# Attention transposes of tiles 1 to 7 moved from the TensorE/PSUM path to DMA transposes on the sync queue, with the output projection and first-layernorm schedule shifted to match

A Trainium2 kernel in raw Bass for eight cores, reviewed for correctness before it was run.

## The reference

~~~python
import numpy as np
import jax
import jax.numpy as jnp
def _softmax(x, axis=-1):
    return jax.nn.softmax(x, axis=axis)
def _gelu(x):
    return jax.nn.gelu(x, approximate=True)
def _silu(x):
    return jax.nn.silu(x)
def _sigmoid(x):
    return jax.nn.sigmoid(x)
def _layernorm(x, axis=-1, eps=1e-5):
    m = jnp.mean(x, axis=axis, keepdims=True)
    v = jnp.var(x, axis=axis, keepdims=True)
    return (x - m) / jnp.sqrt(v + eps)
def _scatter_add(tgt, idx, src, axis=0):
    return tgt.at[idx].add(src)
def _segment_sum(src, seg, n):
    return jax.ops.segment_sum(src, seg, n)
kernel_name = 'mk_seq_postln_d1_jaxref_1024_c9778b'
def setup_inputs(seed: int = 0):
    np.random.seed(seed)
    _w = jnp.asarray
    def _L0_attn_setup():
        import jax, jax.numpy as jnp
        import numpy as np
        HEADS = 16
        DIM_HEAD = 64
        WINDOW = 128
        LOOK_BACKWARD = 1
        LOOK_FORWARD = 0
        THETA = 10000.0
        PAD_VALUE = -1
        def look_around(x, backward, forward, pad_value, axis):
            w = x.shape[axis]
            size = backward + forward + 1
            pads = [(0, 0)] * x.ndim
            pads[axis] = (backward, forward)
            p = jnp.pad(x, pads, constant_values=pad_value)
            segs = [jax.lax.slice_in_dim(p, s, s + w, axis=axis) for s in range(size)]
            return jnp.concatenate(segs, axis=axis + 1)
        def rotate_half(t):
            t1, t2 = jnp.split(t, 2, axis=-1)
            return jnp.concatenate([-t2, t1], axis=-1)
        key = jax.random.key(seed)
        k1, k2, k3 = jax.random.split(key, 3)
        dim = 1024
        x = jax.random.normal(k1, (4, 4096, dim), dtype=jnp.float32)
        W_qkv = jax.random.normal(k2, (dim, 3 * HEADS * DIM_HEAD), dtype=jnp.float32) * dim ** (-0.5)
        W_out = jax.random.normal(k3, (HEADS * DIM_HEAD, dim), dtype=jnp.float32) * (HEADS * DIM_HEAD) ** (-0.5)
        return {'x': x, 'W_qkv': W_qkv, 'W_out': W_out}
    _L0_attn_in = _L0_attn_setup()
    def _L0_ffn_setup():
        import jax, jax.numpy as jnp
        import numpy as np
        DIM = 1024
        HIDDEN = 3072
        SCALE = 1.0 / 127.0
        def _dequant(w_int, dtype):
            return w_int.astype(dtype) * jnp.asarray(SCALE, dtype)
        key = jax.random.key(seed)
        k_x, k_g, k_u, k_d = jax.random.split(key, 4)
        x = jax.random.normal(k_x, (4, 2048, DIM), dtype=jnp.float32)
        w_gate = jax.random.randint(k_g, (HIDDEN, DIM), -127, 128, dtype=jnp.int32)
        w_up = jax.random.randint(k_u, (HIDDEN, DIM), -127, 128, dtype=jnp.int32)
        w_down = jax.random.randint(k_d, (DIM, HIDDEN), -127, 128, dtype=jnp.int32)
        return {'x': x, 'w_gate': w_gate, 'w_up': w_up, 'w_down': w_down}
    _L0_ffn_in = _L0_ffn_setup()
    _d = {
        "L0_attn_x": _L0_attn_in["x"],
        "L0_attn_W_qkv": _L0_attn_in["W_qkv"],
        "L0_attn_W_out": _L0_attn_in["W_out"],
        "L0_ffn_w_gate": _L0_ffn_in["w_gate"],
        "L0_ffn_w_up": _L0_ffn_in["w_up"],
        "L0_ffn_w_down": _L0_ffn_in["w_down"],
    }
    _x0 = _d["L0_attn_x"]
    _d["L0_attn_x"] = jax.random.normal(jax.random.fold_in(jax.random.key(seed), 1), (16, 2048, 1024), dtype=_x0.dtype)
    del _x0
    return _d
def reference(L0_attn_x, L0_attn_W_qkv, L0_attn_W_out, L0_ffn_w_gate, L0_ffn_w_up, L0_ffn_w_down):
    def _L0_attn_ref(x, W_qkv, W_out):
        import jax, jax.numpy as jnp
        import numpy as np
        HEADS = 16
        DIM_HEAD = 64
        WINDOW = 128
        LOOK_BACKWARD = 1
        LOOK_FORWARD = 0
        THETA = 10000.0
        PAD_VALUE = -1
        def look_around(x, backward, forward, pad_value, axis):
            w = x.shape[axis]
            size = backward + forward + 1
            pads = [(0, 0)] * x.ndim
            pads[axis] = (backward, forward)
            p = jnp.pad(x, pads, constant_values=pad_value)
            segs = [jax.lax.slice_in_dim(p, s, s + w, axis=axis) for s in range(size)]
            return jnp.concatenate(segs, axis=axis + 1)
        def rotate_half(t):
            t1, t2 = jnp.split(t, 2, axis=-1)
            return jnp.concatenate([-t2, t1], axis=-1)
        b, n, dim = x.shape
        h, dh, ws = (HEADS, DIM_HEAD, WINDOW)
        w = n // ws
        j = ws * (LOOK_BACKWARD + LOOK_FORWARD + 1)
        qkv = x @ W_qkv
        q, k, v = jnp.split(qkv, 3, axis=-1)
        def to_bhwnd(t):
            return t.reshape(b, n, h, dh).transpose(0, 2, 1, 3).reshape(b, h, w, ws, dh)
        bq = to_bhwnd(q) * dh ** (-0.5)
        bk = look_around(to_bhwnd(k), LOOK_BACKWARD, LOOK_FORWARD, float(PAD_VALUE), axis=2)
        bv = look_around(to_bhwnd(v), LOOK_BACKWARD, LOOK_FORWARD, float(PAD_VALUE), axis=2)
        inv_freq = 1.0 / THETA ** (jnp.arange(0, dh, 2, dtype=jnp.float32) / dh)
        t_pos = jnp.arange(j, dtype=jnp.float32)
        freqs = t_pos[:, None] * inv_freq[None, :]
        freqs = jnp.concatenate([freqs, freqs], axis=-1)
        q_freqs = freqs[-ws:]
        bq = bq * jnp.cos(q_freqs) + rotate_half(bq) * jnp.sin(q_freqs)
        bk = bk * jnp.cos(freqs) + rotate_half(bk) * jnp.sin(freqs)
        sim = jnp.einsum('bhwid,bhwjd->bhwij', bq, bk)
        seq = jnp.arange(n).reshape(w, ws)
        bq_t = seq[:, :, None]
        bq_k = look_around(seq[None], LOOK_BACKWARD, LOOK_FORWARD, PAD_VALUE, axis=1)[0]
        bq_k = bq_k[:, None, :]
        pad_mask = bq_k == PAD_VALUE
        causal_mask = (bq_t < bq_k) | (bq_t > bq_k + ws * LOOK_BACKWARD)
        mask = causal_mask | pad_mask
        mask_value = -jnp.finfo(sim.dtype).max
        sim = jnp.where(mask, mask_value, sim)
        attn = jax.nn.softmax(sim, axis=-1)
        out = jnp.einsum('bhwij,bhwjd->bhwid', attn, bv)
        out = out.reshape(b, h, n, dh).transpose(0, 2, 1, 3).reshape(b, n, h * dh)
        return out @ W_out
    def _L0_ffn_ref(x, w_gate, w_up, w_down):
        import jax, jax.numpy as jnp
        import numpy as np
        DIM = 1024
        HIDDEN = 3072
        SCALE = 1.0 / 127.0
        def _dequant(w_int, dtype):
            return w_int.astype(dtype) * jnp.asarray(SCALE, dtype)
        wg = _dequant(w_gate, x.dtype)
        wu = _dequant(w_up, x.dtype)
        wd = _dequant(w_down, x.dtype)
        gate = jnp.einsum('bsd,hd->bsh', x, wg)
        up = jnp.einsum('bsd,hd->bsh', x, wu)
        h = jax.nn.silu(gate) * up
        return jnp.einsum('bsh,dh->bsd', h, wd)
    x = L0_attn_x
    x = _layernorm(x + _L0_attn_ref(x, L0_attn_W_qkv, L0_attn_W_out), axis=-1)
    x = _layernorm(x + _L0_ffn_ref(x, L0_ffn_w_gate, L0_ffn_w_up, L0_ffn_w_down), axis=-1)
    return x
~~~

## The kernel before

This version passed the check below.

Parts that the change does not touch are left out, as marked.

~~~python
import numpy as np
import ml_dtypes
import concourse.bass as bass
import concourse.mybir as mybir
from concourse.bass_utils import run_bass_kernel_spmd
from contextlib import ExitStack
F32 = mybir.dt.float32
F16 = mybir.dt.float16
BF16 = mybir.dt.bfloat16
I32 = mybir.dt.int32
AF = mybir.ActivationFunctionType
ALU = mybir.AluOpType
NCORES = 8
B, S, D = 16, 2048, 1024
H, DH, WS = 16, 64, 128
HID = 3072
SEQ_PER_CORE = B // NCORES
TOK = SEQ_PER_CORE * S
TILE = 512
NT = TOK // TILE
TPS = NT // SEQ_PER_CORE
WPT = TILE // WS
DC = D // 128
HC = HID // 128
NPAIR = 8
NQKV = 24
LEAD = 7
ORDER = [0, 1, 2, 16, 17, 18, 19] + list(range(3, 16)) + [20, 21, 22, 23]
PLACE = {g: k for k, g in enumerate(ORDER)}
SLOT = {(22 * k) // 16: ORDER[LEAD + k] for k in range(NQKV - LEAD)}
# ... lines 31 to 34 left out
FREE_1 = [2, 2, 7, 8, 9, 10, 13, 14]
THETA = 10000.0
ESHIFT = 5.0
EPS = 1e-5
QKV_BANK = [0, 1, 2, 3] + [(4, 6, 7, 5)[i % 4] for i in range(20)]
QKV_BANK_1 = [6, 7, 6, 7, 0, 4, 0, 4, 0, 4, 6, 7, 5, 4] + [(6, 7, 5, 4)[i % 4] for i in range(10)]
QK_BANK_0 = [4, 5, 6, 7, 4, 5, 6, 7] + [6, 7] * 4
V_BANKS_0 = [4, 5, 6, 7, 0, 1, 2, 3]
D_BANK = [6, 7, 6, 7, 6, 7, 6, 7]
O_BANK = [[7, 6], [7, 6], [7, 6], [6, 7]]
def bank_of(t, i):
    if t == 0:
        return QK_BANK_0[i]
    return QKV_BANK_1[i] if t == 1 else QKV_BANK[PLACE[i]]
def gu_bank(t, hc):
    if t == NT - 1 and hc >= 2:
        return 6 if hc == 2 else 2 * ((hc - 1) % 2)
    return 2 * (hc % 2)
def slot_of(t):
# ... lines 54 to 82 left out
def build_core_program():
    nc = bass.Bass("TRN2", target_bir_lowering=False)
    x_fm = nc.dram_tensor("x_fm", [SEQ_PER_CORE, D, S], F32, kind="ExternalInput").ap()
    x_tm = nc.dram_tensor("x_tm", [SEQ_PER_CORE, S, D], F32, kind="ExternalInput").ap()
    wqk_d = nc.dram_tensor("wqk_d", [16, 128, 1024], F32, kind="ExternalInput").ap()
    wv_d = nc.dram_tensor("wv_d", [8, 128, 1024], F32, kind="ExternalInput").ap()
    wo_d = nc.dram_tensor("wo_d", [8, 128, 1024], F32, kind="ExternalInput").ap()
    wgu_d = nc.dram_tensor("wgu_d", [HC, 128, 2048], I32, kind="ExternalInput").ap()
    wd_d = nc.dram_tensor("wd_d", [HC, 128, 1024], I32, kind="ExternalInput").ap()
    out_tm = nc.dram_tensor("out_tm", [SEQ_PER_CORE, S, D], F32, kind="ExternalOutput").ap()
    cst = {k: nc.inline_tensor(v, "c_" + k).ap() for k, v in _host_tables().items()}
    with ExitStack() as top:
        sb = lambda name, shape, dt: top.enter_context(nc.sbuf_tensor(name, shape, dt))
# ... lines 96 to 127 left out
        ps = lambda name, shape: top.enter_context(nc.psum_tensor(name, shape, F32))
        sc = ps("sc", [128, 2048])
        pvb = ps("pvb", [128, 1024])
        dn = ps("dn", [128, 1024])
        def bank(b):
            if b < 4:
                return sc[:, b * 512:(b + 1) * 512]
            if b < 6:
                return pvb[:, (b - 4) * 512:(b - 3) * 512]
            return dn[:, (b - 6) * 512:(b - 5) * 512]
        names = ["const", "tab", "ones", "x16a", "x16b", "x1", "wo", "wd", "xt0_ld2", "xt0_ld3",
                 "qk_mm", "v_mm", "s_mm", "pv_mm", "t_mm", "o_mm", "ty_mm", "g_mm", "u_mm", "d_mm",
                 "qk_ev", "v_ev", "exp", "t_ev", "ty_ev", "y_turn", "silu", "ln1", "rstd1", "ln2", "rstd2",
                 "rope_c", "rope_s", "rope", "mask", "rec", "nrm", "r1", "bn1", "ag1", "y", "h",
                 "r2", "bn2", "ag2", "fin", "carry"]
        names += [f"{n}{i}" for n in ("gu_ld", "qk_ld") for i in range(3)]
        names += [f"{n}{i}" for n in ("rot", "xt_ld", "out_st") for i in range(2)]
        names += [f"q0_ld{i}" for i in range(16)]
        names += [f"g0_ld{i}" for i in range(12)]
        names += [f"gx{i}" for i in range(6)]
        names += [f"rot0_{i}" for i in range(8)] + [f"wv{i}" for i in range(DC)]
        G = {n: top.enter_context(nc.semaphore("s_" + n)) for n in names}
        gu_ld = [G[f"gu_ld{i}"] for i in range(3)]
# ... lines 151 to 180 left out
        wd16 = wd.ap().bitcast(F16)
        attn0 = [wd16[:, (20 + i) * 1024:(21 + i) * 1024] for i in range(WPT)]
        pt_of = lambda t, u: wd16[:, (16 + u % 4) * 1024:(17 + u % 4) * 1024] if t == 0 and u % 4 >= 2 else pt[u % 2].ap()
        attn0_w = wd16[:, 20480:24576].rearrange("p (w c) -> p w c", w=WPT)
        x1_home = [qk[0], qk[1], qk[2], attn_tm]
        def x_of(t, dc):
            if t == 1:
                return x1_home[dc // 2][:, (dc % 2) * TILE:(dc % 2 + 1) * TILE]
            return x16[:, dc * TILE:(dc + 1) * TILE]
        gx_home = [x16.ap().bitcast(BF16)[:, i * 2048:(i + 1) * 2048] for i in range(2)]
        gx_home += [wv.ap().bitcast(BF16)[:, i * 2048:(i + 1) * 2048] for i in range(4)]
        xt0 = [gu[2].ap().bitcast(F16)[:, i * 1024:(i + 1) * 1024] for i in range(2)]
        k3 = k_sb.ap().rearrange("p (c n) -> p c n", c=DC)
        q3 = q_sb.ap().rearrange("p (c n) -> p c n", c=DC)
        y3 = y_fm.ap().rearrange("p (c n) -> p c n", c=DC)
        v4 = vhat.ap().rearrange("p (s h c) -> p s h c", s=5, h=H)
        pv3 = pvb.ap().rearrange("p (h c) -> p h c", h=8)
        tr16 = pvb.ap().bitcast(F16)[:, 0:1024]
        tr16_0 = [sc.ap().bitcast(F16)[:, 1024:2048], sc.ap().bitcast(F16)[:, 2048:3072]]
        trbf = pvb.ap().bitcast(BF16)[:, 1024:2048]
        trbf0 = sc.ap().bitcast(BF16)[:, 3072:4096]
        ty_bank = lambda t, w: trbf if t or w == 3 else trbf0
        ty_count = lambda t: 4 + t
        cosb = cs[:, 0:TILE].unsqueeze(1).broadcast_to([128, 2, TILE])
        sinb = cs[:, TILE:2 * TILE].unsqueeze(1).broadcast_to([128, 2, TILE])
        maskb = mask.ap().unsqueeze(1).broadcast_to([128, 4, 256])
        def ring(n):
            return n if n < 24 * (NT - 1) + 9 else n - 6
        def rows_of(t, w):
            c0 = (t % TPS) * TILE + w * 128
            return t // TPS, c0, c0 + 128
        def on_tensor(e):
            def qkv(t, i):
                dst = bank(bank_of(t, i))
                if i == 0 and t:
                    if t == 1:
# ... lines 217 to 220 left out
                if t > 1 and PLACE[i] in (5, 6):
                    e.wait_ge(G["r1"], 8 * (t - 1) + PLACE[i] + 2)
                if t == 0:
                    if i < 4:
                        e.wait_ge(G["v_ev"], i + 1)
                    else:
                        e.wait_ge(G["qk_ev"], i - 3 if i < 8 else i - 1)
                elif t == 1 and i < 14:
                    if i in (4, 5):
                        e.wait_ge(G["exp"] if i == 4 else G["nrm"], 15 if i == 4 else 8)
                    elif i < 10:
                        e.wait_ge(G["qk_ev"], 15 + i)
                    elif i < 12:
                        e.wait_ge(G["r1"], i - 3)
                    elif i == 12:
                        e.wait_ge(G["ty_ev"], 4)
                    else:
                        e.wait_ge(G["qk_ev"], 26)
                elif t == 1 or PLACE[i] >= 8:
                    last = i - 4 if t == 1 else ORDER[PLACE[i] - 4]
                    if last < 16:
                        e.wait_ge(G["qk_ev"], 16 * t + last + 1)
                    else:
                        e.wait_ge(G["v_ev"], 8 * t + last - 15)
                if i < 16:
                    if t < 2:
# ... lines 247 to 252 left out
                    for dc in range(DC):
                        mm = e.matmul(out=dst, lhsT=wt[:, dc * 128:(dc + 1) * 128],
                                      rhs=x_of(t, dc),
                                      start=(dc == 0), stop=(dc == DC - 1))
                    mm.then_inc(G["qk_mm"], 1)
                else:
                    w, half = (i - 16) // 2, i % 2
                    for dc in range(DC):
                        mm = e.matmul(out=dst, lhsT=x_of(t, dc)[:, w * 128:(w + 1) * 128],
                                      rhs=wv[:, dc * 1024 + half * 512:dc * 1024 + (half + 1) * 512],
                                      start=(dc == 0), stop=(dc == DC - 1))
                    mm.then_inc(G["v_mm"], 1)
            def first_values():
                for dc in range(DC):
# ... lines 267 to 271 left out
                    for b in V_BANKS_0:
# ... lines 273 to 276 left out
                        if dc == DC - 1:
                            mm.then_inc(G["v_mm"], 1)
            def scores(t, u):
                w, g = unit_of(t, u)
# ... lines 281 to 283 left out
                if t == 0 and u >= 2:
                    e.wait_ge(G["exp"], u - 1)
                if u < 2 and t:
                    e.wait_ge(G["h"], 24 * t - 1 + u)
                for pp in range(2):
                    c = 2 * g + pp
                    for blk in range(2):
                        if blk == 0 and w == 0 and t % TPS == 0:
                            continue
                        for sub in range(2):
# ... lines 294 to 296 left out
                            mm = e.matmul(out=sc[:, o0:o0 + 128],
                                          lhsT=k_sb[sub * 64:sub * 64 + 64, k0:k0 + 128],
                                          rhs=q_sb[sub * 64:sub * 64 + 64, q0:q0 + 128],
                                          start=True, stop=True)
                mm.then_inc(G["s_mm"], 1)
            def pv(t, p):
                e.wait_ge(G["mask"], 16 * t + 2 * p + 2)
                for u in (2 * p, 2 * p + 1):
                    w, g = unit_of(t, u)
                    for hh in range(4):
# ... lines 307 to 309 left out
                        for blk in range(2):
# ... lines 311 to 313 left out
                            mm = e.matmul(out=pvb[:, o0:o0 + 65],
                                          lhsT=pt_of(t, u)[:, pc + blk * 128:pc + (blk + 1) * 128],
                                          rhs=v4[:, w + blk, hd, :],
                                          start=(blk == 0 or only), stop=(blk == 1))
                mm.then_inc(G["pv_mm"], 1)
            def down(t, p, c0, c1):
                w, half = p // 2, p % 2
                if p == 0 and c0 == 0:
                    e.wait_ge(G["h"], 24 * (t + 1) - 4)
                    if t == 0:
                        e.wait_ge(G["wd"], 16 * HC)
                if p == 0 and c0 <= HC - 4 < c1:
                    late = True
                else:
                    late = False
                for hc in range(c0, c1):
                    if late and hc == HC - 4:
                        e.wait_ge(G["h"], 24 * (t + 1))
                    mm = e.matmul(out=bank(D_BANK[p]),
                                  lhsT=h_sb[:, hc * TILE + w * 128:hc * TILE + (w + 1) * 128],
                                  rhs=wd[:, hc * 1024 + half * 512:hc * 1024 + (half + 1) * 512],
                                  start=(hc == 0), stop=(hc == HC - 1))
                if c1 == HC:
                    mm.then_inc(G["d_mm"], 1)
            def d_bank_free(t, p):
                if t == NT:
                    if p >= 2:
                        e.wait_ge(G["r2"], 8 * (t - 1) + p - 1)
                    return
                if p == 2:
                    e.wait_ge(G["r2"], 8 * (t - 1) + 1)
                elif p >= 3:
                    e.wait_ge(G["r1"], 8 * t + p - 2)
            def transp(t, w):
                e.wait_ge(G["nrm"], 8 * t + 2 * w + 2 if t else 7 + w // 2)
                src = attn_tm if t else attn0[w]
                dst = tr16_0[w % 2] if t == 0 else tr16
                if t == 0 and w == 0:
                    e.wait_ge(G["exp"], 15)
                for dc in range(DC):
                    mm = e.transpose(out=dst[:, dc * 128:(dc + 1) * 128],
                                     in_=src[:, dc * 128:(dc + 1) * 128], identity=id16[:])
                mm.then_inc(G["t_mm"], 1)
            def outp(t, w):
                e.wait_ge(G["t_ev"], 4 * t + w + 1)
                if t == 0 and w == 0:
                    e.wait_ge(G["wo"], 16 * 8)
                for half in range(2):
                    if t == 0:
                        if w == 0:
                            e.wait_ge(G["qk_ev"], 20 - half)
                        else:
                            e.wait_ge(G["r1"], 2 * w - 1 + half if w < 3 else 6 - half)
                    elif w == 3 and half == 0:
                        e.wait_ge(G["r1"], 8 * t + 6)
                    elif t:
                        e.wait_ge(G["r2"], 8 * (t - 1) + (2 * w + 2 + half if w < 3 else 8))
                    for f in range(DC):
                        mm = e.matmul(out=bank(O_BANK[w][half]), lhsT=attn_fm[:, f * 128:(f + 1) * 128],
                                      rhs=wo[:, f * 1024 + half * 512:f * 1024 + (half + 1) * 512],
                                      start=(f == 0), stop=(f == DC - 1))
                    mm.then_inc(G["o_mm"], 1)
            def y_transp(t, w):
                e.wait_ge(G["y"], 4 * t + w + 1)
                if t == 0 and 0 < w < 3:
                    e.wait_ge(G["ty_ev"], w)
                dst = ty_bank(t, w)
                for dc in range(DC):
                    mm = e.transpose(out=dst[:, dc * 128:(dc + 1) * 128],
                                     in_=y_tm[:, w * 1024 + dc * 128:w * 1024 + (dc + 1) * 128],
                                     identity=idbf[:])
                mm.then_inc(G["ty_mm"], 1)
            def gate_up(t, hc, w0=0, w1=WPT):
                n = 24 * t + hc
                b0 = gu_bank(t, hc)
                if hc == 0 or w0:
                    if t:
                        e.wait_ge(G["y_turn"], 48 * t)
                    if w1 == WPT:
                        e.wait_ge(G["ty_ev"], ty_count(t))
                elif hc >= 2:
                    if t == NT - 1 and hc == 2:
                        e.wait_ge(G["r1"], 8 * t + 8)
                    else:
                        e.wait_ge(G["h"], n - 2 if t == NT - 1 and hc < 5 else n - 1)
                if n < 12:
                    wt = g0_home[n]
# ... lines 401 to 408 left out
                for part in range(2):
# ... lines 410 to 414 left out
                    if w1 == WPT:
                        mm.then_inc(G["g_mm"] if part == 0 else G["u_mm"], 1)
            e.wait_ge(G["const"], 16 * 4)
            first_values()
            for i in range(10):
                qkv(0, i)
            e.wait_ge(G["v_ev"], 8)
            for p in range(NPAIR):
                scores(0, 2 * p)
# ... lines 424 to 448 left out
            qkv(1, 11)
            for hc in range(HC):
                gate_up(0, hc)
                if hc in slot_of(0):
                    qkv(1, slot_of(0)[hc])
            for t in range(1, NT + 1):
                prev = t - 1
                if t == NT:
                    for p in range(NPAIR):
                        d_bank_free(t, p)
                        down(prev, p, 0, HC)
                    break
                e.wait_ge(G["v_ev"], 8 * (t + 1))
                e.wait_ge(G["rope"], 8 * (t + 1))
                for p in range(NPAIR):
                    if p:
                        if p >= 3 and p % 2 == 1:
                            e.wait_ge(G["t_ev"], 4 * t + (p - 3) // 2 + 1)
                        pv(t, p - 1)
                    scores(t, 2 * p)
                    if p == 0:
                        down(prev, 0, 0, HC // 2)
                        scores(t, 1)
                        down(prev, 0, HC // 2, HC)
                        continue
                    scores(t, 2 * p + 1)
                    if p % 2 == 0:
                        w = (p - 2) // 2
                        d_bank_free(t, p)
                        down(prev, p, 0, HC // 2)
                        transp(t, w)
                        down(prev, p, HC // 2, HC)
                        outp(t, w)
                    else:
                        d_bank_free(t, p)
                        if p == 7 and t == NT - 1:
                            down(prev, p, 0, 14)
                            continue
                        down(prev, p, 0, HC)
                pv(t, 7)
                if t == NT - 1:
                    down(prev, 7, 14, 19)
                    transp(t, 3)
                    down(prev, 7, 19, HC)
                    outp(t, 3)
                    gate_up(t, 0, 0, 3)
                    gate_up(t, 1, 0, 3)
                    y_transp(t, 3)
                    gate_up(t, 2, 0, 3)
                    for hc in range(3):
                        gate_up(t, hc, 3, 4)
                    for hc in range(3, HC):
                        gate_up(t, hc)
                    continue
# ... lines 503 to 515 left out
        def on_scalar(e):
            def qkv_out(t, i):
                src = bank(bank_of(t, i))
                if i < 16:
                    j = i // 2
                    e.wait_ge(G["qk_mm"], 16 * t + i + 1)
                    if i % 2 == 0 and t:
                        e.wait_ge(G["rope"], 8 * t + j - 1 if t > 1 else FREE_1[j])
                    e.copy(out=raw_of(t, j)[:, (i % 2) * 512:(i % 2 + 1) * 512], in_=src).then_inc(G["qk_ev"], 1)
                else:
                    w, half = (i - 16) // 2, i % 2
                    e.wait_ge(G["v_mm"], 8 * t + i - 15)
                    e.copy(out=v4[:, 1 + w, 8 * half:8 * half + 8, 0:64],
                           in_=src.rearrange("p (h c) -> p h c", h=8)).then_inc(G["v_ev"], 1)
            def exp(t, u):
                sb0 = (u % 2) * 1024
                e.wait_ge(G["s_mm"], 16 * t + u + 1)
                if unit_of(t, u)[0] == 0 and t % TPS == 0:
                    e.activation(out=pt_of(t, u).rearrange("p (x c) -> p x c", c=256)[:, :, 128:256],
                                 in_=sc[:, sb0:sb0 + 1024].rearrange("p (x c) -> p x c", c=256)[:, :, 128:256],
                                 func=AF.Exp, bias=consts[:, 0:1],
                                 scale=consts[:, 5:6]).then_inc(G["exp"], 1)
                else:
                    e.activation(out=pt_of(t, u), in_=sc[:, sb0:sb0 + 1024], func=AF.Exp,
                                 bias=consts[:, 0:1], scale=consts[:, 5:6]).then_inc(G["exp"], 1)
            def t_out(t, w):
                e.wait_ge(G["t_mm"], 4 * t + w + 1)
                e.copy(out=attn_fm[:], in_=tr16 if t else tr16_0[w % 2]).then_inc(G["t_ev"], 1)
            def ty_out(t, w):
                e.wait_ge(G["ty_mm"], ty_count(t) if w == 3 else w + 1)
                e.copy(out=y3[:, :, w * 128:(w + 1) * 128],
                       in_=ty_bank(t, w).rearrange("p (c n) -> p c n", c=DC)).then_inc(G["ty_ev"], 1)
            def rstd_1(t, w):
                n = 4 * t + w
                e.wait_ge(G["ag1"], n + 1)
                e.activation(out=rs1[:, 0:1], in_=ag1[:, 1:2], func=AF.Ln,
                             bias=consts[:, 3:4]).then_inc(G["ln1"], 1)
                e.wait_ge(G["ln1"], n + 1)
                e.activation(out=rs1[:, 1:2], in_=rs1[:, 0:1], func=AF.Exp,
                             scale=consts[:, 4:5]).then_inc(G["rstd1"], 1)
            def rstd_2(t, w):
                n = 4 * t + w
                e.wait_ge(G["ag2"], n + 1)
                e.activation(out=rs2[:, 0:1], in_=ag2[:, 1:2], func=AF.Ln,
                             bias=consts[:, 3:4]).then_inc(G["ln2"], 1)
                e.wait_ge(G["ln2"], n + 1)
                e.activation(out=rs2[:, 1:2], in_=rs2[:, 0:1], func=AF.Exp,
                             scale=consts[:, 4:5]).then_inc(G["rstd2"], 1)
            def silu(t, hc):
                n = 24 * t + hc
                e.wait_ge(G["g_mm"], n + 1)
                if n >= 2:
                    e.wait_ge(G["h"], n - 1)
                e.activation(out=a_sb[hc % 2], in_=bank(gu_bank(t, hc)), func=AF.Silu,
                             scale=consts[:, 1:2]).then_inc(G["silu"], 1)
            e.wait_ge(G["const"], 16 * 4)
            e.wait_ge(G["ones"], 1)
            for n, b in enumerate(V_BANKS_0):
                e.wait_ge(G["v_mm"], n + 1)
                e.copy(out=v4[:, 1 + b // 2, 8 * (b % 2):8 * (b % 2) + 8, 0:64],
                       in_=bank(b).rearrange("p (h c) -> p h c", h=8)).then_inc(G["v_ev"], 1)
            for i in range(10):
                qkv_out(0, i)
# ... lines 579 to 598 left out
            qkv_out(1, 9)
            rstd_1(0, 3)
            qkv_out(1, 10)
            ty_out(0, 3)
            qkv_out(1, 11)
            for hc in range(HC):
                silu(0, hc)
                if hc in slot_of(0):
                    qkv_out(1, slot_of(0)[hc])
            for t in range(1, NT):
                nxt = t + 1 < NT
                for p in range(NPAIR):
                    exp(t, 2 * p)
                    exp(t, 2 * p + 1)
                    if p % 2 == 0 and p >= 2:
                        if t:
                            rstd_2(t - 1, (p - 2) // 2)
                        t_out(t, (p - 2) // 2)
                    elif p >= 3:
                        rstd_1(t, (p - 3) // 2)
                if nxt:
                    rstd_2(t - 1, 3)
                    qkv_out(t + 1, ORDER[0])
                t_out(t, 3)
                if nxt:
                    qkv_out(t + 1, ORDER[1])
                    qkv_out(t + 1, ORDER[2])
                rstd_1(t, 3)
                if nxt:
                    qkv_out(t + 1, ORDER[3])
                ty_out(t, 3)
                if not nxt:
                    rstd_2(t - 1, 3)
                if nxt:
                    for k in range(4, LEAD):
                        qkv_out(t + 1, ORDER[k])
                for hc in range(HC):
                    silu(t, hc)
                    if nxt and hc in SLOT:
# ... lines 638 to 640 left out
        def on_vector(e):
# ... lines 642 to 646 left out
            def rope_cos(t, j):
                if j == 0:
                    e.wait_ge(G["tab"], 16 * (t + 1))
                e.wait_ge(G["qk_ev"], 16 * t + 2 * j + 2)
                e.tensor_tensor(out=rope_dst(j), in0=raw_of(t, j).rearrange("p (c n) -> p c n", c=2),
                                in1=cosb, op=ALU.mult).then_inc(G["rope_c"], 1)
# ... lines 653 to 659 left out
            def mask_p(t, u):
                e.wait_ge(G["exp"], 16 * t + u + 1)
                p3 = pt_of(t, u).rearrange("p (x c) -> p x c", c=256)
                if unit_of(t, u)[0] == 0 and t % TPS == 0:
                    e.tensor_tensor(out=p3[:, :, 128:256], in0=p3[:, :, 128:256], in1=maskb[:, :, 128:256],
                                    op=ALU.min).then_inc(G["mask"], 1)
                else:
                    e.tensor_tensor(out=p3, in0=p3, in1=maskb, op=ALU.min).then_inc(G["mask"], 1)
            def norm_p(t, p):
                n = 8 * t + p
                e.wait_ge(G["pv_mm"], n + 1)
                e.reciprocal(out=recb.ap().unsqueeze(2), in_=pv3[:, :, 64:65]).then_inc(G["rec"], 1)
                e.wait_ge(G["rec"], n + 1)
                half = p % 2
                if t == 0:
                    g = p // 2
                    e.tensor_tensor(out=attn0_w[:, 2 * half:2 * half + 2, 256 * g:256 * g + 256].rearrange(
                                        "p w (h c) -> p w h c", h=4),
                                    in0=pv3[:, :, 0:64].rearrange("p (w h) c -> p w h c", w=2),
                                    in1=recb.ap().rearrange("p (w h) -> p w h", w=2).unsqueeze(3).broadcast_to(
                                        [128, 2, 4, 64]),
                                    op=ALU.mult).then_inc(G["nrm"], 1)
                    return
                e.tensor_tensor(out=attn_tm[:, half * 512:(half + 1) * 512].rearrange("p (h c) -> p h c", h=8),
                                in0=pv3[:, :, 0:64], in1=recb.ap().unsqueeze(2).broadcast_to([128, 8, 64]),
                                op=ALU.mult).then_inc(G["nrm"], 1)
            def res_1(t, w, half):
                n = 4 * t + w
                if n in (2, 3):
                    e.wait_ge(G["xt0_ld2"] if n == 2 else G["xt0_ld3"], 16)
                elif half == 0:
                    e.wait_ge(xt_ld[n % 2], 16 * max(1, n // 2))
                xw = xt0[n - 2] if n in (2, 3) else xt[n % 2]
                hs = slice(half * 512, (half + 1) * 512)
                if t == 0 and w and half == 0:
                    e.wait_ge(G["y"], n)
                e.wait_ge(G["o_mm"], 2 * n + half + 1)
                e.tensor_tensor(out=r1[:, hs], in0=bank(O_BANK[w][half]), in1=xw[:, hs],
                                op=ALU.add).then_inc(G["r1"], 1)
                e.wait_ge(G["r1"], 2 * n + half + 1)
                e.bn_stats(out=st1[:, 6 * half:6 * half + 6], in_=r1[:, hs]).then_inc(G["bn1"], 1)
                if half == 1:
                    e.wait_ge(G["bn1"], 2 * n + 2)
                    e.bn_aggr(out=ag1[:], in_=st1[:]).then_inc(G["ag1"], 1)
            def y_norm(t, w):
                n = 4 * t + w
                e.wait_ge(G["rstd1"], n + 1)
                e.tensor_scalar(out=y_tm[:, w * 1024:(w + 1) * 1024], in0=r1[:], scalar1=ag1[:, 0:1],
                                scalar2=rs1[:, 1:2], op0=ALU.subtract, op1=ALU.mult).then_inc(G["y"], 1)
            def res_2(t, p):
# ... lines 710 to 715 left out
                e.scalar_tensor_tensor(out=r2[n % 2][:, hs], in0=bank(D_BANK[p]), scalar=consts[:, 2:3],
                                       in1=y_tm[:, w * 1024 + half * 512:w * 1024 + (half + 1) * 512],
                                       op0=ALU.mult, op1=ALU.add).then_inc(G["r2"], 1)
                e.wait_ge(G["r2"], 8 * t + p + 1)
                e.bn_stats(out=st2[:, 6 * half:6 * half + 6], in_=r2[n % 2][:, hs]).then_inc(G["bn2"], 1)
                if half == 1:
                    e.wait_ge(G["bn2"], 2 * n + 2)
                    e.bn_aggr(out=ag2[:], in_=st2[:]).then_inc(G["ag2"], 1)
            def final(t, w):
                n = 4 * t + w
                e.wait_ge(G["rstd2"], n + 1)
                e.tensor_scalar(out=r2[n % 2][:], in0=r2[n % 2][:], scalar1=ag2[:, 0:1],
                                scalar2=rs2[:, 1:2], op0=ALU.subtract, op1=ALU.mult).then_inc(G["fin"], 1)
            def h_mul(t, hc):
                n = 24 * t + hc
                e.wait_ge(G["silu"], n + 1)
                e.wait_ge(G["u_mm"], n + 1)
                e.tensor_tensor(out=h_sb[:, hc * TILE:(hc + 1) * TILE], in0=a_sb[hc % 2],
                                in1=bank(gu_bank(t, hc) + 1), op=ALU.mult).then_inc(G["h"], 1)
            def carry():
                e.tensor_copy(out=k3[:, :, 0:128], in_=k3[:, :, 512:640]).then_inc(G["carry"], 1)
# ... lines 737 to 777 left out
            norm_p(0, 7)
            for w in range(WPT):
                res_1(0, w, 0)
                res_1(0, w, 1)
                y_norm(0, w)
                rope_cos(1, w)
                rope_sin(1, w)
            rope_cos(1, 4)
            for hc in range(HC):
                h_mul(0, hc)
                rope_among(1, hc)
            for t in range(1, NT):
                nxt = t + 1 < NT
                for p in range(NPAIR):
                    if p >= 3 and p % 2 == 1:
                        res_1(t, (p - 3) // 2, 1)
                    if p:
                        norm_p(t, p - 1)
                    mask_p(t, 2 * p)
                    mask_p(t, 2 * p + 1)
                    if p == 4 and (t + 1) % TPS:
                        carry()
                    if p % 2 == 0 and p >= 2 and t:
                        final(t - 1, (p - 2) // 2)
                    if p >= 3 and p % 2 == 1:
                        y_norm(t, (p - 3) // 2)
                    if nxt or p < 7:
                        res_2(t - 1, p)
                    if p % 2 == 0 and p >= 2:
                        res_1(t, (p - 2) // 2, 0)
                norm_p(t, 7)
                if nxt:
                    final(t - 1, 3)
                    rope_cos(t + 1, 0)
                else:
                    res_2(t - 1, 7)
                res_1(t, 3, 0)
                res_1(t, 3, 1)
                y_norm(t, 3)
                if nxt:
                    rope_sin(t + 1, 0)
                else:
                    final(t - 1, 3)
                for hc in range(HC):
                    h_mul(t, hc)
                    if nxt:
                        rope_among(t + 1, hc)
            for p in range(NPAIR):
                res_2(NT - 1, p)
                if p % 2 == 1:
                    final(NT - 1, p // 2)
        def on_gpsimd(e):
# ... lines 830 to 834 left out
            def xt_load(n):
# ... lines 836 to 842 left out
                if n >= 2:
                    e.wait_ge(G["r1"], 2 * (n - 1))
                e.dma_start(out=xt[n % 2][:], in_=x_tm[s, a:b, :]).then_inc(xt_ld[n % 2], 16)
            def qk_load(t, i):
# ... lines 847 to 850 left out
            def gu_load(n):
                r = ring(n)
                if n >= 15:
                    e.wait_ge(G["u_mm"], n - 8 if n > r and r < 24 * (NT - 1) + 6 else n - 2)
                elif n == 14:
                    e.wait_ge(G["r1"], 8)
                else:
                    e.wait_ge(G["qk_mm"], 32)
                e.dma_start(out=gu[r % 3][:], in_=wgu_d[n % HC]).then_inc(gu_ld[r % 3], 16)
            def gx_load(i):
                e.dma_start(out=gx_home[i], in_=wgu_d[3 + i]).then_inc(G[f"gx{i}"], 16)
# ... lines 862 to 881 left out
            for dc in range(DC):
                e.dma_start(out=wo[:, dc * 1024:(dc + 1) * 1024], in_=wo_d[dc]).then_inc(G["wo"], 16)
            g0_loads(0, 9)
            e.wait_ge(G["pv_mm"], 8)
            g0_loads(9, 10)
            e.wait_ge(G["t_mm"], 4)
            g0_loads(10, 12)
            for hc in range(HC):
# ... lines 890 to 896 left out
            for t in range(1, NT):
# ... lines 898 to 913 left out
                else:
                    e.wait_ge(G["qk_mm"], 16 * NT)
                    e.wait_ge(G["v_mm"], 8 * NT)
                    for i in range(6):
                        gx_load(i)
# ... lines 919 to 922 left out
        def on_sync(e):
            def rotate(t, j):
                e.wait_ge(G["qk_ev"], 16 * t + 2 * j + 2)
                raw, turned = raw_of(t, j), rot_of(t, j)
                done = rot_done(t, j)[0]
# ... lines 928 to 930 left out
            def tab_load(t):
                if t:
                    e.wait_ge(G["rope"], 8 * t)
                e.dma_start(out=cs[:], in_=cst["cs"][t % TPS]).then_inc(G["tab"], 16)
            def store(t, w):
                n = 4 * t + w
                s, a, b = rows_of(t, w)
                e.wait_ge(G["fin"], n + 1)
                e.dma_start(out=out_tm[s, a:b, :], in_=r2[n % 2][:]).then_inc(out_st[n % 2], 16)
            def turn_y(t, w):
                e.wait_ge(G["y"], 4 * t + w + 1)
                e.dma_start(out=y3[:, :, w * 128:(w + 1) * 128], in_=y_tm[:, w * 1024:(w + 1) * 1024],
                            transpose=True).then_inc(G["y_turn"], 16)
            e.dma_start(out=consts[:], in_=cst["consts"]).then_inc(G["const"], 16)
            e.dma_start(out=mask[:], in_=cst["mask"]).then_inc(G["const"], 16)
            e.dma_start(out=id16[:], in_=cst["id16"]).then_inc(G["const"], 16)
            e.dma_start(out=idbf[:], in_=cst["idbf"]).then_inc(G["const"], 16)
            tab_load(0)
            for j in range(8):
                rotate(0, j)
            for t in range(NT):
                nxt = t + 1 < NT
                if nxt:
                    tab_load(t + 1)
                if t:
                    for w in range(WPT):
                        store(t - 1, w)
                        if w < 3:
                            turn_y(t, w)
                if nxt:
                    for j in range(8):
                        rotate(t + 1, j)
            for w in range(WPT):
                store(NT - 1, w)
            e.wait_ge(out_st[0], 16 * 2 * NT)
            e.wait_ge(out_st[1], 16 * 2 * NT)
        with nc.Block("layer") as blk:
            blk.tensor(on_tensor)
# ... lines 969 to 974 left out
_NC_CACHE = {}
# ... lines 976 to 1016 left out
~~~

## The change

For every tile after the first, windows 0 to 2 of the attention output are transposed into `attn_fm` by DMA, one half at a time, instead of by TensorE transposes and a ScalarE copy. This frees TensorE, PSUM bank 4 and ScalarE inside the pair loop. The output projection of a window moves one pair later to hide the DMA latency. The residual, rstd and `y_norm` steps, the bank choice and the semaphore thresholds move with it.

~~~diff
--- before.py
+++ after.py
@@ -40,9 +40,12 @@
 QKV_BANK_1 = [6, 7, 6, 7, 0, 4, 0, 4, 0, 4, 6, 7, 5, 4] + [(6, 7, 5, 4)[i % 4] for i in range(10)]
 QK_BANK_0 = [4, 5, 6, 7, 4, 5, 6, 7] + [6, 7] * 4
 V_BANKS_0 = [4, 5, 6, 7, 0, 1, 2, 3]
 D_BANK = [6, 7, 6, 7, 6, 7, 6, 7]
-O_BANK = [[7, 6], [7, 6], [7, 6], [6, 7]]
+def o_bank(t, w, half):
+    if w < 3 and t == 0 or w == 2 and t == NT - 1:
+        return 7 - half
+    return 6 + half
 def bank_of(t, i):
     if t == 0:
         return QK_BANK_0[i]
     return QKV_BANK_1[i] if t == 1 else QKV_BANK[PLACE[i]]
@@ -136,9 +139,9 @@
                 return pvb[:, (b - 4) * 512:(b - 3) * 512]
             return dn[:, (b - 6) * 512:(b - 5) * 512]
         names = ["const", "tab", "ones", "x16a", "x16b", "x1", "wo", "wd", "xt0_ld2", "xt0_ld3",
                  "qk_mm", "v_mm", "s_mm", "pv_mm", "t_mm", "o_mm", "ty_mm", "g_mm", "u_mm", "d_mm",
-                 "qk_ev", "v_ev", "exp", "t_ev", "ty_ev", "y_turn", "silu", "ln1", "rstd1", "ln2", "rstd2",
+                 "qk_ev", "v_ev", "exp", "t_ev", "ty_ev", "y_turn", "at_turn0", "at_turn1", "silu", "ln1", "rstd1", "ln2", "rstd2",
                  "rope_c", "rope_s", "rope", "mask", "rec", "nrm", "r1", "bn1", "ag1", "y", "h",
                  "r2", "bn2", "ag2", "fin", "carry"]
         names += [f"{n}{i}" for n in ("gu_ld", "qk_ld") for i in range(3)]
         names += [f"{n}{i}" for n in ("rot", "xt_ld", "out_st") for i in range(2)]
@@ -191,8 +194,9 @@
         gx_home += [wv.ap().bitcast(BF16)[:, i * 2048:(i + 1) * 2048] for i in range(4)]
         xt0 = [gu[2].ap().bitcast(F16)[:, i * 1024:(i + 1) * 1024] for i in range(2)]
         k3 = k_sb.ap().rearrange("p (c n) -> p c n", c=DC)
         q3 = q_sb.ap().rearrange("p (c n) -> p c n", c=DC)
+        afm3 = attn_fm.ap().rearrange("p (c n) -> p c n", c=DC)
         y3 = y_fm.ap().rearrange("p (c n) -> p c n", c=DC)
         v4 = vhat.ap().rearrange("p (s h c) -> p s h c", s=5, h=H)
         pv3 = pvb.ap().rearrange("p (h c) -> p h c", h=8)
         tr16 = pvb.ap().bitcast(F16)[:, 0:1024]
@@ -200,8 +204,9 @@
         trbf = pvb.ap().bitcast(BF16)[:, 1024:2048]
         trbf0 = sc.ap().bitcast(BF16)[:, 3072:4096]
         ty_bank = lambda t, w: trbf if t or w == 3 else trbf0
         ty_count = lambda t: 4 + t
+        t_count = ty_count
         cosb = cs[:, 0:TILE].unsqueeze(1).broadcast_to([128, 2, TILE])
         sinb = cs[:, TILE:2 * TILE].unsqueeze(1).broadcast_to([128, 2, TILE])
         maskb = mask.ap().unsqueeze(1).broadcast_to([128, 4, 256])
         def ring(n):
@@ -339,12 +344,12 @@
                 if t == NT:
                     if p >= 2:
                         e.wait_ge(G["r2"], 8 * (t - 1) + p - 1)
                     return
-                if p == 2:
-                    e.wait_ge(G["r2"], 8 * (t - 1) + 1)
-                elif p >= 3:
-                    e.wait_ge(G["r1"], 8 * t + p - 2)
+                if p == 2 or p == 3:
+                    e.wait_ge(G["r2"], 8 * (t - 1) + p - 1)
+                elif p >= 4:
+                    e.wait_ge(G["r1"], 8 * t + p - 3 + (1 if p == 7 and t == NT - 1 else 0))
             def transp(t, w):
                 e.wait_ge(G["nrm"], 8 * t + 2 * w + 2 if t else 7 + w // 2)
                 src = attn_tm if t else attn0[w]
                 dst = tr16_0[w % 2] if t == 0 else tr16
@@ -354,23 +359,31 @@
                     mm = e.transpose(out=dst[:, dc * 128:(dc + 1) * 128],
                                      in_=src[:, dc * 128:(dc + 1) * 128], identity=id16[:])
                 mm.then_inc(G["t_mm"], 1)
             def outp(t, w):
-                e.wait_ge(G["t_ev"], 4 * t + w + 1)
-                if t == 0 and w == 0:
-                    e.wait_ge(G["wo"], 16 * 8)
+                if t == 0:
+                    e.wait_ge(G["t_ev"], w + 1)
+                    if w == 0:
+                        e.wait_ge(G["wo"], 16 * 8)
+                elif w == 3:
+                    e.wait_ge(G["t_ev"], t_count(t))
+                else:
+                    e.wait_ge(G["at_turn0"], 16 * (3 * (t - 1) + w + 1))
+                    e.wait_ge(G["at_turn1"], 16 * (3 * (t - 1) + w + 1))
                 for half in range(2):
                     if t == 0:
                         if w == 0:
                             e.wait_ge(G["qk_ev"], 20 - half)
                         else:
                             e.wait_ge(G["r1"], 2 * w - 1 + half if w < 3 else 6 - half)
-                    elif w == 3 and half == 0:
-                        e.wait_ge(G["r1"], 8 * t + 6)
-                    elif t:
-                        e.wait_ge(G["r2"], 8 * (t - 1) + (2 * w + 2 + half if w < 3 else 8))
+                    elif w == 3 and t == NT - 1:
+                        e.wait_ge(G["r2"] if half else G["r1"], 8 * t if half else 8 * t + 6)
+                    elif w == 3:
+                        e.wait_ge(G["r1"], 8 * t + 5 + half)
+                    else:
+                        e.wait_ge(G["r2"], 8 * (t - 1) + 2 * w + 3 + half - (1 if w == 2 and t == NT - 1 else 0))
                     for f in range(DC):
-                        mm = e.matmul(out=bank(O_BANK[w][half]), lhsT=attn_fm[:, f * 128:(f + 1) * 128],
+                        mm = e.matmul(out=bank(o_bank(t, w, half)), lhsT=attn_fm[:, f * 128:(f + 1) * 128],
                                       rhs=wo[:, f * 1024 + half * 512:f * 1024 + (half + 1) * 512],
                                       start=(f == 0), stop=(f == DC - 1))
                     mm.then_inc(G["o_mm"], 1)
             def y_transp(t, w):
@@ -461,31 +474,25 @@
                 e.wait_ge(G["v_ev"], 8 * (t + 1))
                 e.wait_ge(G["rope"], 8 * (t + 1))
                 for p in range(NPAIR):
                     if p:
-                        if p >= 3 and p % 2 == 1:
-                            e.wait_ge(G["t_ev"], 4 * t + (p - 3) // 2 + 1)
                         pv(t, p - 1)
                     scores(t, 2 * p)
                     if p == 0:
                         down(prev, 0, 0, HC // 2)
                         scores(t, 1)
                         down(prev, 0, HC // 2, HC)
                         continue
                     scores(t, 2 * p + 1)
-                    if p % 2 == 0:
-                        w = (p - 2) // 2
+                    if p == 7 and t == NT - 1:
+                        outp(t, 2)
                         d_bank_free(t, p)
-                        down(prev, p, 0, HC // 2)
-                        transp(t, w)
-                        down(prev, p, HC // 2, HC)
-                        outp(t, w)
-                    else:
-                        d_bank_free(t, p)
-                        if p == 7 and t == NT - 1:
-                            down(prev, p, 0, 14)
-                            continue
-                        down(prev, p, 0, HC)
+                        down(prev, p, 0, 14)
+                        continue
+                    d_bank_free(t, p)
+                    down(prev, p, 0, HC)
+                    if p >= 3 and p % 2 == 1:
+                        outp(t, (p - 3) // 2)
                 pv(t, 7)
                 if t == NT - 1:
                     down(prev, 7, 14, 19)
                     transp(t, 3)
@@ -538,9 +545,9 @@
                 else:
                     e.activation(out=pt_of(t, u), in_=sc[:, sb0:sb0 + 1024], func=AF.Exp,
                                  bias=consts[:, 0:1], scale=consts[:, 5:6]).then_inc(G["exp"], 1)
             def t_out(t, w):
-                e.wait_ge(G["t_mm"], 4 * t + w + 1)
+                e.wait_ge(G["t_mm"], w + 1 if t == 0 else t_count(t))
                 e.copy(out=attn_fm[:], in_=tr16 if t else tr16_0[w % 2]).then_inc(G["t_ev"], 1)
             def ty_out(t, w):
                 e.wait_ge(G["ty_mm"], ty_count(t) if w == 3 else w + 1)
                 e.copy(out=y3[:, :, w * 128:(w + 1) * 128],
@@ -610,15 +617,15 @@
                 for p in range(NPAIR):
                     exp(t, 2 * p)
                     exp(t, 2 * p + 1)
                     if p % 2 == 0 and p >= 2:
-                        if t:
-                            rstd_2(t - 1, (p - 2) // 2)
-                        t_out(t, (p - 2) // 2)
-                    elif p >= 3:
-                        rstd_1(t, (p - 3) // 2)
+                        rstd_2(t - 1, (p - 2) // 2)
+                    if p % 2 == 0 and p >= 4:
+                        rstd_1(t, (p - 4) // 2)
                 if nxt:
                     rstd_2(t - 1, 3)
+                rstd_1(t, 2)
+                if nxt:
                     qkv_out(t + 1, ORDER[0])
                 t_out(t, 3)
                 if nxt:
                     qkv_out(t + 1, ORDER[1])
@@ -670,8 +677,10 @@
                 e.wait_ge(G["pv_mm"], n + 1)
                 e.reciprocal(out=recb.ap().unsqueeze(2), in_=pv3[:, :, 64:65]).then_inc(G["rec"], 1)
                 e.wait_ge(G["rec"], n + 1)
                 half = p % 2
+                if t and p >= 2:
+                    e.wait_ge(G[f"at_turn{half}"], 16 * (3 * (t - 1) + p // 2))
                 if t == 0:
                     g = p // 2
                     e.tensor_tensor(out=attn0_w[:, 2 * half:2 * half + 2, 256 * g:256 * g + 256].rearrange(
                                         "p w (h c) -> p w h c", h=4),
@@ -693,9 +702,9 @@
                 hs = slice(half * 512, (half + 1) * 512)
                 if t == 0 and w and half == 0:
                     e.wait_ge(G["y"], n)
                 e.wait_ge(G["o_mm"], 2 * n + half + 1)
-                e.tensor_tensor(out=r1[:, hs], in0=bank(O_BANK[w][half]), in1=xw[:, hs],
+                e.tensor_tensor(out=r1[:, hs], in0=bank(o_bank(t, w, half)), in1=xw[:, hs],
                                 op=ALU.add).then_inc(G["r1"], 1)
                 e.wait_ge(G["r1"], 2 * n + half + 1)
                 e.bn_stats(out=st1[:, 6 * half:6 * half + 6], in_=r1[:, hs]).then_inc(G["bn1"], 1)
                 if half == 1:
@@ -788,29 +797,31 @@
                 rope_among(1, hc)
             for t in range(1, NT):
                 nxt = t + 1 < NT
                 for p in range(NPAIR):
-                    if p >= 3 and p % 2 == 1:
-                        res_1(t, (p - 3) // 2, 1)
+                    if p % 2 == 0 and p >= 4:
+                        res_1(t, (p - 4) // 2, 1)
                     if p:
                         norm_p(t, p - 1)
                     mask_p(t, 2 * p)
                     mask_p(t, 2 * p + 1)
                     if p == 4 and (t + 1) % TPS:
                         carry()
-                    if p % 2 == 0 and p >= 2 and t:
+                    if p % 2 == 0 and p >= 2:
                         final(t - 1, (p - 2) // 2)
-                    if p >= 3 and p % 2 == 1:
-                        y_norm(t, (p - 3) // 2)
+                    if p % 2 == 0 and p >= 4:
+                        y_norm(t, (p - 4) // 2)
                     if nxt or p < 7:
                         res_2(t - 1, p)
-                    if p % 2 == 0 and p >= 2:
-                        res_1(t, (p - 2) // 2, 0)
+                    if p % 2 == 1 and p >= 3:
+                        res_1(t, (p - 3) // 2, 0)
                 norm_p(t, 7)
+                res_1(t, 2, 1)
                 if nxt:
                     final(t - 1, 3)
                     rope_cos(t + 1, 0)
-                else:
+                y_norm(t, 2)
+                if not nxt:
                     res_2(t - 1, 7)
                 res_1(t, 3, 0)
                 res_1(t, 3, 1)
                 y_norm(t, 3)
@@ -936,8 +947,14 @@
                 n = 4 * t + w
                 s, a, b = rows_of(t, w)
                 e.wait_ge(G["fin"], n + 1)
                 e.dma_start(out=out_tm[s, a:b, :], in_=r2[n % 2][:]).then_inc(out_st[n % 2], 16)
+            def turn_attn(t, w, half):
+                e.wait_ge(G["nrm"], 8 * t + 2 * w + half + 1)
+                if w and half == 0:
+                    e.wait_ge(G["o_mm"], 8 * t + 2 * w)
+                e.dma_start(out=afm3[:, 4 * half:4 * half + 4, :], in_=attn_tm[:, half * 512:(half + 1) * 512],
+                            transpose=True).then_inc(G[f"at_turn{half}"], 16)
             def turn_y(t, w):
                 e.wait_ge(G["y"], 4 * t + w + 1)
                 e.dma_start(out=y3[:, :, w * 128:(w + 1) * 128], in_=y_tm[:, w * 1024:(w + 1) * 1024],
                             transpose=True).then_inc(G["y_turn"], 16)
@@ -952,12 +969,24 @@
                 nxt = t + 1 < NT
                 if nxt:
                     tab_load(t + 1)
                 if t:
-                    for w in range(WPT):
-                        store(t - 1, w)
-                        if w < 3:
-                            turn_y(t, w)
+                    turn_attn(t, 0, 0)
+                    turn_attn(t, 0, 1)
+                    store(t - 1, 0)
+                    turn_attn(t, 1, 0)
+                    turn_attn(t, 1, 1)
+                    store(t - 1, 1)
+                    turn_y(t, 0)
+                    turn_attn(t, 2, 0)
+                    turn_attn(t, 2, 1)
+                    store(t - 1, 2)
+                    turn_y(t, 1)
+                    if nxt:
+                        store(t - 1, 3)
+                    turn_y(t, 2)
+                    if not nxt:
+                        store(t - 1, 3)
                 if nxt:
                     for j in range(8):
                         rotate(t + 1, j)
             for w in range(WPT):
~~~

## The check

The check is the build for the chip, then a run in the instruction-level simulator with its race detector on. The run must end, and the outputs must be finite and agree with the reference within bounds. The ways it can end:

A. it passes
B. a data race: two accesses to the same memory (SBUF, PSUM or DRAM) that nothing orders, a PSUM bank conflict among them
C. a semaphore race: a wait that different increments can meet, or an increment or clear that is not ordered with a wait and can change what the wait sees
D. deadlock or hang: instructions wait on each other for ever, whether the build finds the cycle, the simulator stops, or the run times out
E. NaN or inf turns up in an output or on the way
F. wrong values: finite, but they differ from the reference by more than the check allows
G. a read of memory that was never written or still holds another tile's data, or an access out of bounds
H. the build refuses the kernel: no space, an operand or instruction that the hardware rules do not allow, or a check of the builder such as low-precision accumulation
I. the chip stops the program with an error

## The review, before the run

**Banks 6 and 7.** For t in 1..6 the TensorE order is down 2, down 3, outp 0, down 4, down 5, outp 1, down 6, down 7, outp 2.
- outp(t,w) waits r2 >= 8(t-1)+2w+3+half. These are the readers res_2(t-1,2w+2) and res_2(t-1,2w+3), on banks 6 and 7.
- `d_bank_free` for p >= 4 waits r1 >= 8t+p-3, which is the matching res_1. outp(t,3) waits 8t+5 and 8t+6. Both are right.

**Last tile.** outp(7,2) uses 7 then 6.
- Half 0 waits only r2 >= 8(t-1)+6, yet bank 7 was last read by res_1(7,1,1). pv(t,6) already waited for mask 16t+14, and VectorE issues that mask after its own r1 wait in res_1(t,1,1). Safe.
- down(prev,7) waits 8t+5. outp(t,3) waits 8t+6 for bank 6 and r2 8t for bank 7. Safe.

**`attn_tm`.** norm_p(t,p) with p >= 2 waits `16 * (3 * (t - 1) + p // 2)`, exactly the DMA of the previous window's half. Window 3 is read by transp, and the next norm_p follows through pv_mm. Safe.

**`attn_fm`.** turn_attn(t,w) with w > 0 waits o_mm >= 8t+2w, so outp(t,w-1) is finished. At w = 0 the chain outp(t-1,3), pv(t,0), norm_p(t,0), nrm covers it. t_out(t,3) follows transp(t,3), which sits behind outp(t,2) on TensorE. Safe.

**Counts.** t_mm and t_ev reach 4 at t=0, then gain one per tile, so `t_count` = 4+t. at_turn0 and at_turn1 gain three DMAs of 16 per tile. The next DMA on either is issued only after a norm_p that waited for the last one, so no two increments overlap.

**Deadlock.** The sync order was traced against VectorE: turn 0 (pairs 1, 2), store 0, turn 1 (pairs 3, 4), store 1, turn_y 0, turn 2 (pairs 5, 6), store 2, turn_y 1. Each waits only on earlier work. The `final(t-1,3)` and turn_y(t,2) swap for the last tile matches VectorE. rstd_1(t,2) needs outp(t,2), which precedes pv(t,7). No cycle found.

**Layout.** `afm3[p,c,n]` takes the same values as the TensorE transposes. The DMA form follows `turn_y`, and all transposes stay on one queue. Numerics do not change.

**r1, the least trusted place.** y_norm(t,w) reads all of `r1`, and res_1(t,w+1,0) overwrites `r1[:, 0:512]`, both on VectorE.
- The old code always put an own-engine wait between them for t >= 1: the r2 wait in res_2 or the rec wait in norm_p.
- The new code still does for w = 0 (res_2(t-1,4)), for w = 1 (res_2(t-1,6)), and for w = 2 of the last tile (res_2(t-1,7)).
- For t = 1..6 and w = 2, VectorE now runs `rope_cos(t + 1, 0)`, `y_norm(t, 2)`, `res_1(t, 3, 0)` with nothing between the last two.

The waits inside res_1(t,3,0) do not help. `xt_ld` comes from a load gated on r1 >= 8t+4. o_mm 8t+7 comes from outp(t,3), gated on t_ev and r1 8t+5. Neither follows y_norm(t,2).

The explicit guard reads `if t == 0 and w and half == 0: e.wait_ge(G["y"], n)`, so it does not apply to tiles 1 to 6. Its only purpose is this same-engine write-after-read, which suggests the detector does not accept program order for it. The Trainium skill's VectorE page likewise says that same-engine order is not a data fence, although what it measures there is read-after-write. An in-order engine would probably still give right values, so the exposure is the race detector.

Chances: A 0.35, B 0.52, C 0.03, D 0.04, E 0.005, F 0.02, G 0.01, H 0.02, I 0.005.

Forecast: B

## The result

The version failed with a data race.

~~~text
RaceCondition: Single-core race (core 0)
WRITE(r1) without proper synchronization with prior op READ(r1) which is DVE instruction #208, but this WRITE is only synchronized with DVE instructions through #205.
Prior Instruction I-11952 : DVE TensorScalarPtr out=[dt.bfloat16@y_tm_set+2048:[[4096, 128], [1, 1024]]] in=[dt.float16@r1_set:[[1024, 128], [1, 1024]], dt.float32@ag1_set:[[2, 128], [1, 1]], dt.float32@rs1_set+1:[[2, 128], [1, 1]]] op0=AluOpType.subtract reverse0=False op1=AluOpType.mult reverse1=False apply_transpose=False is_tensor_scalar_addr=False is_scalar_tensor_tensor=False is_tensor_tensor_scan=False negate_second_output=False  update:S[s_y]++1
Current Instruction I-11955 : DVE TensorTensor out=[dt.float16@r1_set:[[1024, 128], [1, 512]]] in=[dt.float32@dn_set:[[1024, 128], [1, 512]], dt.float16@xt1_set:[[1024, 128], [1, 512]]] op=AluOpType.add  update:S[s_r1]++1
~~~

## The repair

A later version passed the same check. Against the failing version:

~~~diff
--- before.py
+++ after.py
@@ -694,19 +694,19 @@
                                 op=ALU.mult).then_inc(G["nrm"], 1)
             def res_1(t, w, half):
                 n = 4 * t + w
                 if n in (2, 3):
                     e.wait_ge(G["xt0_ld2"] if n == 2 else G["xt0_ld3"], 16)
                 elif half == 0:
                     e.wait_ge(xt_ld[n % 2], 16 * max(1, n // 2))
                 xw = xt0[n - 2] if n in (2, 3) else xt[n % 2]
                 hs = slice(half * 512, (half + 1) * 512)
-                if t == 0 and w and half == 0:
+                if n and half == 0:
                     e.wait_ge(G["y"], n)
                 e.wait_ge(G["o_mm"], 2 * n + half + 1)
                 e.tensor_tensor(out=r1[:, hs], in0=bank(o_bank(t, w, half)), in1=xw[:, hs],
                                 op=ALU.add).then_inc(G["r1"], 1)
                 e.wait_ge(G["r1"], 2 * n + half + 1)
                 e.bn_stats(out=st1[:, 6 * half:6 * half + 6], in_=r1[:, hs]).then_inc(G["bn1"], 1)
                 if half == 1:
                     e.wait_ge(G["bn1"], 2 * n + 2)
                     e.bn_aggr(out=ag1[:], in_=st1[:]).then_inc(G["ag1"], 1)
~~~

## Why

**The two instructions.** The prior op writes `y_tm_set+2048`. `y_norm` writes `y_tm[:, w * 1024:(w + 1) * 1024]`, so w = 2.

The current op adds 512 columns at the start of `dn`, which is bank 6, to `xt1`, and writes columns 0 to 511 of `r1`. `xw` is `xt[n % 2]`, so n is odd. `o_bank(t, 3, 0)` is 6. The pair is therefore `y_norm(t, 2)` followed by `res_1(t, 3, 0)`. It is not in tile 0, where n = 3 would use `xt0`.

**The cause.** After `norm_p(t, 7)` the changed VectorE order, while `nxt` holds, is `res_1(t, 2, 1)`, `final(t - 1, 3)`, `rope_cos(t + 1, 0)`, `y_norm(t, 2)`, `res_1(t, 3, 0)`. `y_norm` reads all 1024 columns of `r1`, and `res_1` then overwrites the first half.

The only wait that names this hazard is guarded by `if t == 0 and w and half == 0:`. In later tiles `res_1(t, 3, 0)` waits, before its write, only on `xt_ld` and `o_mm`. The message agrees: between I-11952 and I-11955 there is room for exactly these two waits.

**Why through #205.** Counting back from #208, `y_norm`: #207 is `rope_cos`, #206 is `final`, and #205 is the `bn_aggr` that ends `res_1(t, 2, 1)`. That `bn_aggr` increments `ag1`. ScalarE's `rstd_1(t, 2)` waits for it, and `y_norm` waits for `rstd1`. This is the last VectorE instruction that came back to VectorE through a semaphore.

The new waits reach no further:
- `o_mm` comes from `outp(t, 3)`, gated for t < 7 by `t_ev` and `r1` at 8t+5.
- The `xt_ld` load is gated by `r1` at 2(n − 1) = 8t+4.

Neither chain contains the `y` increment of `y_norm(t, 2)`.

**Why the version before passed.** There `y_norm(t, 2)` ran at p = 7. `res_2(t - 1, 7)` and `norm_p(t, 7)` came after it and before `res_1(t, 3, 0)`. Their waits on VectorE's own `r2` or `rec` covered the read by accident of order.

In the new order the pairs w = 0 to 1 and 1 to 2 still have `res_2(t - 1, 4)` and `res_2(t - 1, 6)` between them. The last tile has `res_2(t - 1, 7)` before `res_1(t, 3, 0)`. Only the w = 2 to 3 pair of tiles 1 to 6 lost its cover.

**The repair.** Its one changed line is `if n and half == 0:`, so `e.wait_ge(G["y"], n)` now runs in every tile. Each `y_norm` adds one to `y`, and `y_norm` number n − 1 brings it to n. The wait therefore means that the previous window's read of `r1` is complete before the write.

It cannot deadlock, because that `y_norm` stands earlier on the same engine. It cures the missing order and does not merely hide it: the increment is attached to the instruction that reads `r1`. The bank choice, the DMA transposes and the moved thresholds were not altered, and the repaired version passed with them.

**Not settled.** The message does not name the tile. Counted as above, without waits, #208 fits tile 1: tile 0 and tile 1 up to `y_norm(1, 2)` come to about 205 VectorE instructions, and each later tile would add about 129. The lines left out keep the count from being exact. Putting `y_norm(t, 2)` back before an instruction with an own-engine wait would probably also satisfy the check (not run).

## On a chip

Not settled. The Trainium skill's VectorE page says that the drain between two instructions is not a data-visibility fence, but the stale data it measures is same-engine read-after-write. Here a later write follows an earlier read, and nothing shown settles whether `res_1` can overwrite columns that `y_norm` has yet to read.

## The review in hindsight

The review named the exact pair and forecast the right letter. The deciding step was listing, window by window, what stands on VectorE between `y_norm` and the next `res_1`, and finding "with nothing between the last two" for w = 2 of tiles 1 to 6.

It then closed the two remaining escapes by tracing `xt_ld` and `o_mm` to their own gates and concluding "Neither follows y_norm(t,2)". The tool's "through #205" confirms this. It also read the guard `if t == 0 and w and half == 0` as evidence that program order alone would not be accepted, which the result bears out.

Its caution about the chip was sound: it noted that the page it cited measures read-after-write. Its guess that an in-order engine would probably still give right values remains untested.

## What to carry to other kernels

When instructions on one engine are reordered, list for each buffer the reader and the next writer and look for a semaphore wait between them that cannot be met until the reader has finished; here two waits lay between them and neither did that. A wait that belongs to some other step may be the only cover, and moving that step or the reader can remove it. The race detector did not accept program order on VectorE for a write after a read. A guard limited to one trip, such as `t == 0`, deserves the question of what covers the other trips.
